# A change to a kernel

A Trainium2 kernel in raw Bass. Each change is traced through the code before it is run; then its result is given, and at the end why.

## The inputs

From the reference program:

~~~python
kernel_name = 'mk_xattn_ffn_d4_seqx_r8_1cff67'
~~~

The reference program's inputs, by name, type and shape:

~~~text
x: float32 [2, 256, 512]
ctx_4096: float32 [2, 512, 512]
mask_BxSxS2_ff0: float32 [2, 256, 512]
mask_SxS2_bk0: bool [256, 512]
L0_xattn_wq: float32 [512, 4096]
L0_xattn_wk: float32 [512, 1024]
L0_xattn_wv: float32 [512, 1024]
L0_xattn_wo: float32 [4096, 512]
L0_ffn_w12: float32 [1024, 512]
L0_ffn_b12: float32 [1024]
L0_ffn_w3: float32 [512, 512]
L0_ffn_b3: float32 [512]
L1_xattn_Wq: float32 [1536, 512]
L1_xattn_Wk: float32 [384, 512]
L1_xattn_Wv: float32 [384, 512]
L1_xattn_Wo: float32 [512, 1536]
L1_ffn_W_base: float32 [512, 512]
L1_ffn_b_base: float32 [512]
L1_ffn_W_router: float32 [8, 512]
L1_ffn_b_router: float32 [8]
L1_ffn_lora_A: float32 [8, 512, 16]
L1_ffn_lora_B: float32 [8, 16, 512]
L2_xattn_Wq: float32 [512, 4096]
L2_xattn_Wk: float32 [512, 512]
L2_xattn_Wv: float32 [512, 512]
L2_xattn_Wo: float32 [4096, 512]
L2_ffn_A: float32 [64, 16, 512]
L2_ffn_B: float32 [64, 512, 16]
L2_ffn_Wr: float32 [64, 512]
L3_xattn_w_q: float32 [512, 512]
L3_xattn_w_k: float32 [128, 512]
L3_xattn_w_v: float32 [128, 512]
L3_xattn_w_out: float32 [512, 512]
L3_ffn_W1: float32 [2048, 512]
L3_ffn_b1: float32 [2048]
L3_ffn_W2: float32 [512, 2048]
L3_ffn_b2: float32 [512]
~~~

## The kernel

This version passes the check below. Parts that the changes do not touch are left out, as marked.

~~~python
from contextlib import ExitStack
import numpy as np
import concourse.bass as bass
from concourse import mybir
ALU = mybir.AluOpType
ACT = mybir.ActivationFunctionType
AX = mybir.AxisListType
F32 = mybir.dt.float32
F32R = mybir.dt.float32r
BF16 = mybir.dt.bfloat16
U8 = mybir.dt.uint8
P = 128
B, SQ, SK, D = 2, 256, 512, 512
T = B * SQ
C = B * SK
DK = D // P
TT = T // P
HG = 4
NEG = -3.0e38
F32_MAX = 3.4028234663852886e38
MAGIC = 12582912.0
FFN_H = 2048
KB = 1024
class Layer:
    def __init__(self, name, groups, hd, self_keys, kv_every, rope):
        self.name, self.groups, self.hd, self.kv_every, self.rope = name, groups, hd, kv_every, rope
        self.self_keys = self_keys
        self.keys = SK + (SQ if self_keys else 0)
        self.kt = self.keys // P
        self.parts = 3 if self_keys else 2
        self.early = 2
        self.kv_tiles = 3 * self.parts
        self.kv_hi = 2 * self.parts
        self.pieces = [(0, 4), (4, 2)] if self_keys else [(0, 4)]
        self.scale = float(hd) ** -0.5
L0 = Layer("l0", 8, 128, False, 1, True)
L1 = Layer("l1", 4, 96, True, 1, False)
L2 = Layer("l2", 8, 128, True, 2, False)
# ... lines 39 to 47 stand in the diff
        base = nc.sbuf_base
        base = base() if callable(base) else base
        base = (base + 31) // 32 * 32
        def at(name, shape, dt, kb):
            return nc.alloc_sbuf_tensor_at(name, shape, dt, offset=base + int(kb * KB))
        def sem(name):
            return ctx.enter_context(nc.semaphore(name))
        x = at("x", [P, TT, D], F32, 0)
        xn = at("xn", [P, TT, D], F32, 8)
        xT = [at("xT_hi", [P, DK, T], F32R, 16), at("xT_lo", [P, DK, T], F32R, 24)]
        cT = [at("cT_hi", [P, DK, C], F32R, 32), at("cT_lo", [P, DK, C], F32R, 48)]
        W = {"q": [at("wq_hi", [P, 4, 512], F32R, 64), at("wq_lo", [P, 4, 512], F32R, 72)],
# ... lines 60 to 62 left out
        raw_kv = at("raw_kv", [P, 4, 256], F32, 112)
        RAW = {"q": raw_big, "o": raw_big, "kv": raw_kv}
        ident = at("ident", [P, P], F32, 116)
        st = at("st", [P, TT, 6], F32, 116.5)
# ... lines 67 to 70 left out
        one = at("one", [P, 1], F32, 117)
        nmax = at("nmax", [P, TILES], F32, 116.8125)
        rsum = at("rsum", [P, TILES], F32, 116.875)
        rinv = at("rinv", [P, TILES], F32, 116.9375)
        R0 = 117.5
# ... lines 76 to 80 left out
        def attention_space(l):
            s = Space()
            o = R0
            def take(name, shape, dt):
                nonlocal o
                size = int(np.prod(shape[1:])) * 4
                a = at(f"{l.name}_{name}", shape, dt, o)
                o += size / KB
                return a
            s.q = [[take(f"q{i}_{n}", [P, HG, T], F32R) for n in ("hi", "lo")] for i in range(2)]
            s.k = [take("k_hi", [P, B, l.keys], F32R), take("k_lo", [P, B, l.keys], F32R)]
            s.v = [take("v_hi", [P, B, l.kt, P], F32R), take("v_lo", [P, B, l.kt, P], F32R)]
            s.pt = [[take(f"pt{i}_{n}", [P, l.kt, SQ], F32R) for n in ("hi", "lo")] for i in range(2)]
            s.p = take("p", [P, 3, l.keys], F32)
            if l.rope:
                s.cos, s.sin = take("cos", [P, SK], F32), take("sin", [P, SK], F32)
                s.ra, s.rb = take("ra", [P, 2, 512], F32), take("rb", [P, 2, 512], F32)
# ... lines 98 to 116 stand in the diff
        f0_e = at("f0_e", [P, 2, 512], F32, R0 + 3)
        f0_s = at("f0_s", [P, 512], F32, R0 + 7)
        f0_g = at("f0_g", [P, 512], F32, R0 + 9)
        f_h = [at("f_h_hi", [P, 4, T], F32R, R0 + 11), at("f_h_lo", [P, 4, T], F32R, R0 + 19)]
# ... lines 121 to 170 left out
        ps_s = ctx.enter_context(nc.psum_tensor("ps_s", [P, 4, 512], F32))
        ps_t = [ctx.enter_context(nc.psum_tensor(f"ps_t{i}", [P, 512], F32)) for i in range(3)]
        ps_o = ctx.enter_context(nc.psum_tensor("ps_o", [P, 512], F32))
        turn_banks = [ps_t[0], ps_t[1], ps_t[2], ps_o]
        ring = [ps_s[:, i, :] for i in range(4)]
# ... lines 176 to 178 left out
        s_lay = sem("layer_consts_in")
# ... lines 180 to 183 left out
        s_xn = sem("xn_ready")
        w_in = {r: sem(f"w_{r}_in") for r in ("q", "kv", "o", "f")}
        w_rdy = {r: sem(f"w_{r}_split") for r in ("q", "kv", "o", "f")}
        g_full = sem("gemm_tile_full")
        g_hi = sem("gemm_tile_hi_out")
        g_free = sem("gemm_tile_out")
# ... lines 190 to 197 left out
        s_T = sem("probs_turned")
        s_thi = sem("turned_hi_out")
        s_tlo = sem("turned_lo_out")
        s_pv = sem("attention_out_ready")
        s_ohi = sem("attention_out_hi")
        s_olo = sem("attention_out_lo")
        s_rot = sem("rotation_parts")
        s_swap = sem("halves_swapped")
        s_qk = sem("rotated_operand_ready")
        s_nat = [sem("even_rows_in"), sem("odd_rows_in")]
        s_out = sem("stored")
        class Start:
            def __init__(self, g, hi, tile, piece, unit, q, kv, o):
                self.g, self.hi, self.tile, self.piece, self.unit = g, hi, tile, piece, unit
                self.q, self.kv, self.o = q, kv, o
        counts = {n: 0 for n in ("g", "hi", "tile", "piece", "unit", "q", "kv", "o")}
        START = {}
        def phase(name, **adds):
            START[name] = Start(**counts)
            for k, v in adds.items():
                counts[k] += v
        def attention_counts(l):
# ... lines 220 to 222 left out
            phase(l.name, g=8 * n + 2 * kv * parts, hi=4 * n + kv * parts, tile=n * TILES,
                  piece=n * TILES * len(l.pieces) + kv * parts, unit=n * UNITS, q=n, kv=kv, o=n)
        phase("ln0", g=4, hi=4)
        attention_counts(L0)
        phase("ln1", g=4, hi=4)
        phase("f0", g=8 + 4, hi=0, q=1, o=1)
        phase("ln2", g=4, hi=4)
        attention_counts(L1)
        phase("ln3", g=4, hi=4)
        phase("f1", g=4 + 4 + 1 + 4, hi=1, q=1, kv=1, o=1)
        phase("ln4", g=4, hi=4)
        attention_counts(L2)
# ... lines 235 to 241 stand in the diff
            pe.matmul(o, a[0], b[0], start=start, stop=False)
            pe.matmul(o, a[0], b[1], start=False, stop=False)
            return pe.matmul(o, a[1], b[0], start=False, stop=stop)
        def planes(t, *index):
            return [p[index] for p in t]
        def load(sp, role, n, src, before, parts=P, cols=512, tiles=4):
            if before is not None:
                sp.wait_ge(w_rdy[before[0]], before[1] * 8)
            sp.dma_start(RAW[role][0:parts, 0:tiles, 0:cols], src).then_inc(w_in[role], 16)
        def split(pool, role, n, used, piece, parts=P, cols=512):
            if piece == 0:
                pool.wait_ge(w_in[role], n * 16 + 16)
                if used is not None:
                    pool.wait_ge(g_full, used)
            w = RAW[role][0:parts, piece, 0:cols]
            hi = W[role][0][0:parts, piece, 0:cols]
            lo = W[role][1][0:parts, piece, 0:cols]
            pool.tensor_tensor(hi, w, one[0:parts, 0:1].to_broadcast([parts, cols]), ALU.mult).then_inc(w_rdy[role], 1)
            pool.wait_ge(w_rdy[role], n * 8 + (2 * piece + 1))
            pool.tensor_tensor(lo, w, hi.bitcast(F32), ALU.subtract).then_inc(w_rdy[role], 1)
        def split_all(pool, role, n, used, parts=P, cols=512):
            for piece in range(4):
                split(pool, role, n, used, piece, parts, cols)
        class Norm:
            def __init__(self, i):
                self.i, self.c = i, START[f"ln{i}"]
            def dve(self, e, link):
                if self.c.g:
                    e.wait_ge(g_free, self.c.g)
                for t in range(TT - 1 if self.c.g else 0, TT):
                    last = e.bn_stats(st[:, t, :], x[:, t, :])
                link(last)
                for t in range(TT):
                    last = e.bn_aggr(mv[:, t, :], st[:, t, :])
                link(last)
                e.tensor_scalar(veps[:, :], mv[:, :, 1], 1e-5, None, ALU.add).then_inc(s_ve, 1)
# ... lines 278 to 301 left out
        def hi_act(e, dst, src, g, scale=1.0):
            e.wait_ge(g_full, g + 1)
            e.activation(dst, src, ACT.Copy, scale=scale).then_inc(g_hi, 1)
        def lo_dve(e, dst, hi, src, hin, scale=1.0):
# ... lines 306 to 317 left out
        class Job:
            def __init__(self, n, kind, g, i, own, end):
                self.n, self.kind, self.g, self.i, self.own, self.end = n, kind, g, i, own, end
                self.width = SQ if own else 512
                self.hi = self.rope = self.stage = None
# ... lines 323 to 327 left out
        FIRST = {"l0": "k0 v0 q0 q1 q2 q3", "l1": "q0 k0 K0 q1 v0 V0 q2 q3", "l2": "q0 k0 K0 q1 v0 V0 q2 q3"}
        class Attention:
            def __init__(self, l, A, first_before, free=None):
                self.free = free
                self.l, self.s, self.c = l, SP[l.name], START[l.name]
                self.wkv, self.wq, self.wo = A[l.name + "_wkv"], A[l.name + "_wq"], A[l.name + "_wo"]
                self.first_before = first_before
                self.kvs = l.groups // l.kv_every
                self.N = l.groups * TILES
                self.place()
# ... lines 338 to 340 left out
                def job(name, g, slots):
                    kind, i = name[0].lower(), int(name[1])
                    j = Job(len(self.jobs), kind, g, i, name[0].isupper(), slots[-1])
                    self.jobs.append(j)
                    for part, k in enumerate(slots):
                        self.parts.setdefault(k, []).append((j, part))
                    self.ended.setdefault(j.end, []).append(j)
                    if kind == "v":
                        self.values.setdefault((j.end + 2) | 1, []).append(j)
# ... lines 350 to 389 left out
            def bank(self, j):
                return (ring[3], ps_t[2][:, :])[j.n % 2]
            def unit_at(self, k):
                return (k - 5) // 2 if k % 2 and 0 <= k - 5 < self.N else None
            def turned(self, tile):
                return self.c.piece + self.piece[tile, len(self.l.pieces) - 1] + 1
# ... lines 396 to 547 left out
                def take_turn_bank(p):
                    if p >= 2:
                        e.wait_ge(s_tlo, c.piece + p - 1)
                    return ps_t[p % 2]
# ... lines 552 to 733 left out
        def ring_of(n, c):
            return ring[(c.g + n) % 4]
        def turned(e, c, d, n=0):
            if n == 0:
                e.wait_ge(g_free, c.g - 3 + d)
        def take_bank(e, n, c):
            if c.g + n > 3:
                e.wait_ge(g_free, c.g + n - 3)
            return ring_of(n, c)
        def token_gemm(e, n, c, a, b, kts, width=512):
            for t in range(TT):
                o = take_bank(e, n + t, c)
                for k in kts:
                    if c is c1:
                        turned(e, c, k, n + t)
                    mm = passes(e, o[:, 0:width], a(k, t), b(k), k == kts[0], k == kts[-1])
                mm.then_inc(g_full, 1)
        def add_to_x(e, n, c, last=False):
            for t in range(TT):
                e.wait_ge(g_full, c.g + n + t + 1)
                e.tensor_tensor(x[:, t, :], ring_of(n + t, c), x[:, t, :], ALU.add).then_inc(g_free, 1)
                if last and t < TT - 1:
                    e.wait_ge(g_free, c.g + n + t + 1)
                    e.bn_stats(st[:, t, :], x[:, t, :])
# ... lines 758 to 764 left out
        s_f0e, s_f0s, s_f0hi, s_f0lo = (sem(f"f0_{n}") for n in ("exp", "bias_negated", "hi", "lo"))
# ... lines 766 to 854 left out
        def f1_dve(e, link):
# ... lines 856 to 867 left out
            for k in range(8):
                last = e.tensor_scalar(f1_zs[:, :, k:k + 1], f1_c[:, :, k:k + 1], -1.0, 1.0 / (k + 1), ALU.add, ALU.mult)
# ... lines 870 to 880 left out
        c2 = START["f2"]
# ... lines 882 to 920 left out
        def f2_act(e):
            for t in range(TT):
                e.wait_ge(s_f2m, 1)
                e.activation(f2_g[:, t, :], f2_s[:, t, :], ACT.Exp, bias=f2_nm[:, t:t + 1]).then_inc(s_f2e, 1)
            for half in range(2):
                turn_act(e, c2.g + 9 + 4 * half, c2.hi + 4 * half, f2_h[half], banks_at(c2.g + 9 + 4 * half))
        def f2_dve(e, link):
            e.wait_ge(s_f2r, 1)
            e.tensor_copy(f2_tok[0:64, 0, 0, :], ps_t[0][0:64, :]).then_inc(s_f2c, 1)
            e.wait_ge(g_full, c2.g + 1)
            e.tensor_copy(f2_s[:, :, :].rearrange("p t k -> p (t k)"), ring_of(0, c2)[:, 0:256]).then_inc(g_free, 1)
            e.wait_ge(g_free, c2.g + 1)
            for src, k, dst in ((f2_s, 0, f2_a), (f2_a, 1, f2_b)):
                for t in range(TT):
                    last = e.max(f2_m[:, t, k, :], src[:, t, :])
                link(last)
                for t in range(TT):
                    last = e.match_replace(dst[:, t, :], f2_m[:, t, k, :], src[:, t, :], -F32_MAX)
                link(last)
            e.tensor_scalar(f2_nm[:, :], f2_m[:, :, 0, 0], -1.0, None, ALU.mult).then_inc(s_f2m, 1)
# ... lines 941 to 945 left out
            for t in range(TT):
                last = e.tensor_scalar(f2_g[:, t, :], f2_g[:, t, :], f2_r[:, t:t + 1], 2.0, ALU.mult, ALU.mult)
            link(last)
            for half in range(2):
                for t in range(TT):
                    n = 1 + 4 * half + t
                    e.wait_ge(g_full, c2.g + n + 1)
                    e.tensor_tensor(f2_tok[:, half, t, :].rearrange("p (k r) -> p k r", r=16),
                                    ring_of(n, c2).rearrange("p (k r) -> p k r", r=16),
                                    f2_g[:, t, 32 * half:32 * half + 32].unsqueeze(2).to_broadcast([P, 32, 16]),
                                    ALU.mult).then_inc(g_free, 1)
            for half in range(2):
# ... lines 958 to 1164 stand in the diff
                                         "x_int", "summed", "masks", "magnitude", "magnitude_used", "hi", "lo", "used", "h_int", "acc", "finished")}
        scale_bank = [ps_t[2][:, :], ps_o[:, :]]
        def f3_sp(e):
# ... lines 1168 to 1171 left out
            def load_chunk(cc):
                role = "qo"[cc % 2]
# ... lines 1174 to 1180 stand in the diff
            load_chunk(1)
            e.wait_ge(g_full, cf.g - 4)
            e.dma_start(q_b2[:, :], A["f3_b2"]).then_inc(s_lay, 16)
            e.wait_ge(g_full, cf.g)
            rows_in(1)
            rows_in(2)
            load_chunk(2)
# ... lines 1188 to 1194 left out
            for t in range(TT):
                e.wait_ge(s4["finished"], t + 1)
# ... lines 1197 to 1202 stand in the diff
                if cc >= 6:
                    e.wait_ge(s4["used"], 4 * (cc - 5))
                split_all(e, "qo"[cc % 2], (cf.q, cf.o)[cc % 2] + cc // 2, cf.g - 4)
        def f3_pe(e):
            e.wait_ge(g_free, cf.g)
            e.wait_ge(s4["x_outliers"], 1)
            def turn_rows(cc):
                e.wait_ge(s4["rows_int"], cc + 1)
                for part in range(2):
                    n = 2 * cc + part
# ... lines 1213 to 1221 left out
                    mm.then_inc(s4["turned"], 1)
            def turn_largest(which):
                if which == 0:
                    e.wait_ge(s4["largest"], 1)
# ... lines 1226 to 1230 left out
            def spread(which):
                e.wait_ge(s4["diag"], which + 1)
# ... lines 1233 to 1323 left out
        def f3_dve(e, link):
# ... lines 1325 to 1432 left out
            for t in range(TT):
                last = e.tensor_tensor(x[:, t, :], ring[t], x[:, t, :], ALU.add)
# ... lines 1435 to 1447 left out
        def _(e):
# ... lines 1449 to 1467 left out
        def _(e):
# ... lines 1469 to 1473 left out
            for d in range(DK):
                e.wait_ge(s_chi, d + 1)
                e.tensor_tensor(cT[1][:, d, :], craw[:, d, :], cT[0][:, d, :].bitcast(F32), ALU.subtract).then_inc(s_csplit, 1)
# ... lines 1477 to 1501 left out
        def _(e):
# ... lines 1503 to 1510 left out
            f1_pe(e)
            norms[4].pe(e)
# ... lines 1513 to 1518 stand in the diff
            f3_pe(e)
        @block.scalar
        def _(e):
            norms[0].act(e)
            e.wait_ge(s_ctx, 16)
            for d in range(DK):
                e.activation(cT[0][:, d, :], craw[:, d, :], ACT.Copy).then_inc(s_chi, 1)
# ... lines 1526 to 1541 left out
        def _(e):
            links = [0]
            def link(ins):
                links[0] += 1
                ins.then_inc(s_link, 1)
                e.wait_ge(s_link, links[0])
# ... lines 1548 to 1610 left out
    a["l3_wkv"] = np.concatenate([groups(wk.T, 2), groups(i["L3_xattn_w_v"].T, 2)], -1)
# ... lines 1612 to 1614 left out
    lo = (np.arange(128) % 32 >= 16).astype(np.float32)
# ... lines 1616 to 1623 left out
def kernel(**inputs):
# ... lines 1625 to 1631 left out
    A = {k[3:]: nc.dram_tensor(k, v.shape, _mybir.dt.from_np(v.dtype), kind="ExternalInput").ap() for k, v in arrays.items()}
# ... lines 1633 to 1636 left out
~~~

## The check

Each version is built for the chip and then run in the instruction-level simulator with its race detector on. The run must end, and the outputs must be finite and agree with the reference within bounds. A version can fail by a data race, a semaphore race, a deadlock, NaN or inf, wrong values, a read of memory that it has not written, or a refusal by the build. The simulator fills memory that was never written with NaN and refuses most reads of bytes that still belong to an earlier tile.

## Change 1, to the kernel above

~~~diff
--- before.py
+++ after.py
@@ -39,9 +39,6 @@
 TILES = 2 * B * HG
 UNITS = B * HG
 PIPE = TILES + 4
-L3_TILES = 4 * 16
-L3_UNITS = L3_TILES // 2
-L3_PIPE = L3_TILES + 5
 def program(nc, A, out):
     ctx = ExitStack()
     with ctx:
@@ -98,19 +95,23 @@
                 s.mask = take("mask", [P, TT, SK], F32)
             return s
         SP = {l.name: attention_space(l) for l in (L0, L1, L2)}
-        l3x = at("l3_x", [P, 4, T], F32R, R0)
-        l3v = at("l3_v", [P, C // P, 4, 2, 16], F32R, R0 + 8)
-        l3pt = [[at(f"l3_pt{i}_{n}", [P, 4, SQ], F32R, R0 + 12 + 8 * i + 4 * j) for j, n in enumerate(("hi", "lo"))]
+        l3x = [at(f"l3_x{i}", [P, 4, SQ], F32R, R0 + 4 * i) for i in range(2)]
+        l3pt = [[at(f"l3_pt{i}_{n}", [P, 4, SQ], F32R, R0 + 8 + 8 * i + 4 * j) for j, n in enumerate(("hi", "lo"))]
                 for i in range(2)]
-        l3p = at("l3_p", [P, 4, SK], F32, R0 + 28)
-        l3mask = at("l3_mask", [P, 2, SK], F32, R0 + 36)
-        l3m8 = at("l3_m8", [P, 2, SK], U8, R0 + 40)
-        l3sel = at("l3_sel", [P, 2], F32, R0 + 41)
-        l3ot = [at(f"l3_ot_{n}", [P, 4, T], F32R, R0 + 42 + 8 * j) for j, n in enumerate(("hi", "lo"))]
-        l3y = [[at(f"l3_y{g}_{n}", [P, C], F32R, R0 + 58 + 8 * g + 4 * j) for j, n in enumerate(("hi", "lo"))]
-               for g in range(4)]
-        l3t = at("l3_t", [P, 2, 512], F32R, 8)
-        l3k = at("l3_k", [P, 2, 512], F32, 12)
+        l3p = at("l3_p", [P, 6, SK], F32, R0 + 24)
+        l3ot = [at(f"l3_ot_{n}", [P, 4, T], F32R, R0 + 36 + 8 * j) for j, n in enumerate(("hi", "lo"))]
+        l3rb = at("l3_rb", [P, 2, 2, P], F32, R0 + 52)
+        l3v = [at(f"l3_v{i}", [P, 4, 640], F32R, R0 + 54 + 10 * i) for i in range(2)]
+        l3mask = at("l3_mask", [P, 2, SK], F32, R0 + 74)
+        l3y = [[at(f"l3_y{i}_{n}", [P, SK], F32R, R0 + 78 + 4 * i + 2 * j) for j, n in enumerate(("hi", "lo"))]
+               for i in range(2)]
+        l3o = at("l3_o", [P, 2, SQ], F32, R0 + 86)
+        l3r = at("l3_r", [P, 2, SQ], F32, R0 + 88)
+        l3sel = at("l3_sel", [P, 2], F32, 117.25)
+        l3selq = at("l3_selq", [P, 1], F32, 117.28125)
+        l3vs = at("l3_vs", [P, 2, 512], F32, 8)
+        l3t = at("l3_t", [P, 2, SQ], F32R, 12)
+        l3m8 = at("l3_m8", [P, 2, SK], U8, 14)
         f_rowb = at("f_rowb", [P, 512], F32, R0)
         f0_b12 = at("f0_b12", [P, 8], F32, R0 + 2)
         f0_nb = at("f0_nb", [P, 8], F32, R0 + 2.25)
@@ -235,7 +236,7 @@
         phase("ln5", g=4, hi=4)
         phase("f2", g=1 + 8 + 8 + 4, hi=8, q=2, kv=1, o=1)
         phase("ln6", g=4, hi=4)
-        phase("l3", g=2 * (2 + 2 + 2 + 4 + 4), hi=2 * (2 + 2 + 4), q=2, kv=2, o=2)
+        phase("l3", q=2, kv=2, o=2)
         phase("ln7", g=4, hi=4)
         phase("f3", q=4, o=4)
         def passes(pe, o, a, b, start, stop):
@@ -958,207 +959,344 @@
                 turn_dve(e, c2.g + 9 + 4 * half, c2.hi + 4 * half, f2_h[half], banks_at(c2.g + 9 + 4 * half))
             add_to_x(e, 17, c2, True)
         c3 = START["l3"]
-        s3 = {n: sem(f"l3_{n}") for n in ("S", "max", "exp", "rec", "scl", "T", "thi", "tlo", "pv", "ohi", "olo", "zero")}
-        L3_G = 14
+        s3 = {n: sem(f"l3_{n}") for n in ("S", "max", "exp", "rec", "T", "thi", "tlo", "pv", "scaled", "ohi", "olo", "zero", "sel",
+                                         "job_full", "job_hi", "job_out")}
+        N3 = 4 * 32
+        class Job3:
+            def __init__(self, n, kind, blk, i, slots):
+                self.n, self.kind, self.blk, self.i, self.slots, self.end = n, kind, blk, i, slots, slots[-1]
+                self.hi = None
+            def bank(self):
+                if self.n < 4 or self.n == 5:
+                    return ring[self.n % 4 if self.n < 4 else 0]
+                return ring[0] if self.n == L3_JOBS - 1 else ps_t[2][:, :]
+        def l3_plan():
+            jobs = []
+            def job(kind, blk, i, *slots):
+                jobs.append(Job3(len(jobs), kind, blk, i, slots))
+            def queries(blk, first, step):
+                for m in range(4):
+                    s = first + step * m
+                    job("q", blk, m, s, s, s + 1, s + 1)
+            job("k", 0, 0, -6, -6, -6, -6)
+            job("v", 0, 0, -5, -5, -5, -5)
+            for m in range(4):
+                job("q", 0, m, *([m - 4] * 4))
+            job("v", 1, 0, 0, 2, 4, 6)
+            job("k", 1, 0, 8, 10, 12, 14)
+            queries(1, 16, 4)
+            for blk in (2, 3):
+                s = 32 * (blk - 1)
+                job("k", blk, 0, s, s + 1, s + 2, s + 4)
+                job("o", blk - 2, 0, s + 8, s + 9, s + 10, s + 12)
+                job("o", blk - 2, 1, s + 14, s + 15, s + 16, s + 18)
+                queries(blk, s + 20, 3)
+            job("o", 2, 0, 104, 106, 108, 110)
+            job("o", 2, 1, 112, 114, 116, 118)
+            job("o", 3, 0, 128, 129, 130, 134)
+            job("o", 3, 1, 131, 132, 133, 134)
+            for i, j in enumerate(j for j in jobs if j.kind in "kq"):
+                j.hi = i
+            return jobs
+        jobs3 = l3_plan()
+        L3_JOBS = len(jobs3)
+        find3 = {(j.kind, j.blk, j.i): j for j in jobs3}
+        slots3 = range(-4, 136)
+        steps3, ended3 = {}, {}
+        for j in jobs3:
+            for part, k in enumerate(j.slots):
+                steps3.setdefault(k, []).append((j, part))
+            ended3.setdefault(j.end, []).append(j)
+        pieces3, piece_at3, lo_count3 = [], {}, []
+        for k in slots3:
+            if (k + 2) % 32 == 0 and k + 2 < N3:
+                piece_at3["v", (k + 2) // 32] = len(pieces3)
+                pieces3.append("v")
+            if k % 8 == 2 and 0 <= k - 10 < N3:
+                piece_at3["r", (k - 10) // 8] = len(pieces3)
+                pieces3.append("r")
+            if 0 <= k - 2 < N3:
+                piece_at3["t", k - 2] = len(pieces3)
+                pieces3.append("t")
+        for p in range(len(pieces3)):
+            lo_count3.append(sum(x != "r" for x in pieces3[:p + 1]))
+        def l3_tile(i):
+            return i // 32, i // 8 % 4, i // 2 % 4, i % 2
         def l3_sp(e):
-            load(e, "kv", c3.kv, A["l3_wkv"][0], ("kv", c3.kv), cols=192)
+            e.wait_ge(w_rdy["kv"], 8 * c3.kv)
+            e.dma_start(raw_kv[:, :, 0:192], A["l3_wkv"][0]).then_inc(w_in["kv"], 16)
+            e.dma_start(raw_kv[:, :, 192:256], A["l3_wkv"][1][:, :, 128:192]).then_inc(w_in["kv"], 16)
             load(e, "q", c3.q, A["l3_wq"][0], ("q", c3.q))
-            e.wait_ge(g_full, c3.g - 4)
+            e.wait_ge(g_full, c2.g)
             e.dma_start(l3m8[:, :, :], A["l3_mask"]).then_inc(s_lay, 16)
             e.dma_start(l3sel[:, :], A["l3_sel"]).then_inc(s_lay, 16)
-            load(e, "kv", c3.kv + 1, A["l3_wkv"][1], ("kv", c3.kv + 1), cols=192)
+            e.wait_ge(w_rdy["kv"], 8 * (c3.kv + 1))
+            e.dma_start(raw_kv[:, :, 0:128], A["l3_wkv"][1][:, :, 0:128]).then_inc(w_in["kv"], 16)
             load(e, "o", c3.o, A["l3_wo"][0], ("q", c3.q + 1))
             load(e, "q", c3.q + 1, A["l3_wq"][1], ("o", c3.o + 1))
             load(e, "o", c3.o + 1, A["l3_wo"][1], ("q", c3.q + 2))
+        def l3_split_kv(e, which, cols):
+            e.wait_ge(w_in["kv"], 16 * c3.kv + (32 if which == 0 else 48))
+            for piece in range(4):
+                w = raw_kv[:, piece, 0:cols]
+                hi, lo = W["kv"][0][:, piece, 0:cols], W["kv"][1][:, piece, 0:cols]
+                e.tensor_tensor(hi, w, one[:, 0:1].to_broadcast([P, cols]), ALU.mult).then_inc(w_rdy["kv"], 1)
+                e.wait_ge(w_rdy["kv"], 8 * (c3.kv + which) + 2 * piece + 1)
+                e.tensor_tensor(lo, w, hi.bitcast(F32), ALU.subtract).then_inc(w_rdy["kv"], 1)
         def l3_pool_first(e):
-            for g in range(4):
-                if g == 2:
-                    split_all(e, "kv", c3.kv, c2.g + 1, cols=192)
-                    e.wait_ge(g_full, c3.g - 4)
-                for y in range(2):
-                    e.memset(l3y[g][y][:, :].bitcast(F32), 0.0).then_inc(s3["zero"], 1)
+            e.wait_ge(g_full, c2.g + 1)
+            l3_split_kv(e, 0, 256)
+            for par in range(2):
+                e.memset(l3v[par][:, :, :].rearrange("p t c -> p (t c)").bitcast(F32), 0.0).then_inc(s3["zero"], 1)
         def l3_pool(e):
             split_all(e, "q", c3.q, c3.g - 4)
-            split_all(e, "o", c3.o, c3.g - 4)
-            split_all(e, "kv", c3.kv + 1, c3.g + 4, cols=192)
-            for G in range(2):
-                if G == 1:
-                    split_all(e, "o", c3.o + 1, c3.g + L3_G)
-                for i in range(L3_TILES):
-                    e.wait_ge(s3["rec"], G * L3_TILES + i + 1)
-                    e.tensor_tensor(l3p[:, i % 4, :], l3p[:, i % 4, :], rinv[:, i % TILES:i % TILES + 1].to_broadcast([P, SK]),
-                                    ALU.mult).then_inc(s3["scl"], 1)
-                    if i % 16 == 8:
-                        split(e, "q", c3.q + 1 + G, c3.g + L3_G * G + 10, i // 16)
-        def l3_tile(i):
-            return i // 16, i // 4 % 4, i // 2 % 2, i % 2
-        def l3_out(u):
-            return ring[1][:, 0:SQ] if u % 2 else ps_o[:, 0:SQ]
+            for k in slots3:
+                if k == 0:
+                    split_all(e, "o", c3.o, None)
+                if k == 16:
+                    e.wait_ge(s3["job_full"], find3["k", 1, 0].n + 1)
+                    l3_split_kv(e, 1, 128)
+                if k == 33:
+                    e.wait_ge(s3["job_full"], find3["q", 1, 3].n + 1)
+                if 33 <= k < 37:
+                    split(e, "q", c3.q + 1, None, k - 33)
+                if k == 86:
+                    e.wait_ge(s3["job_full"], find3["o", 1, 1].n + 1)
+                if 86 <= k < 90:
+                    split(e, "o", c3.o + 1, None, k - 86)
+                if k % 8 == 5 and 0 <= k - 13 < N3:
+                    u = (k - 13) // 8
+                    blk, m, _, _ = l3_tile(8 * u)
+                    b = blk % 2
+                    hi, lo = [a[:, m, b * SQ:(b + 1) * SQ] for a in l3ot]
+                    e.wait_ge(s3["scaled"], u + 1)
+                    if blk >= 2:
+                        e.wait_ge(s3["job_full"], find3["o", blk - 2, 1].n + 1)
+                    e.tensor_tensor(hi, l3o[:, u % 2, :], one[:, 0:1].to_broadcast([P, SQ]), ALU.mult).then_inc(s3["ohi"], 1)
+                    e.wait_ge(s3["ohi"], u + 1)
+                    e.tensor_tensor(lo, l3o[:, u % 2, :], hi.bitcast(F32), ALU.subtract).then_inc(s3["olo"], 1)
+        def l3_project(e, j, part):
+            if part == 0 and j.n >= 4:
+                e.wait_ge(s3["job_out"], {4: 0, 5: 1, L3_JOBS - 1: j.n - 1}.get(j.n, j.n) or 1)
+            o = j.bank()
+            if j.kind == "o":
+                if part == 0:
+                    e.wait_ge(w_rdy["o"], 8 * (c3.o + j.blk // 2 + 1))
+                e.wait_ge(s3["olo"], 4 * j.blk + part + 1)
+                t = 2 * (j.blk % 2) + j.i
+                mm = passes(e, o, planes(l3ot, slice(None), part, slice(t * P, (t + 1) * P)),
+                            planes(W["o"], slice(None), part, slice(None)), part == 0, part == 3)
+            elif j.kind == "q":
+                b = j.blk % 2
+                if part == 0:
+                    e.wait_ge(w_rdy["q"], 8 * (c3.q + j.blk // 2 + 1))
+                if j.n == 2:
+                    turned(e, c3, part)
+                mm = passes(e, o[:, 0:SQ], planes(W["q"], slice(None), part, slice(j.i * P, (j.i + 1) * P)),
+                            planes(xT, slice(None), part, slice(b * SQ, (b + 1) * SQ)), part == 0, part == DK - 1)
+            else:
+                b = j.blk % 2
+                if part == 0:
+                    e.wait_ge(w_rdy["kv"], 8 * (c3.kv + 1 + (j.kind == "k" and j.blk >= 2)))
+                c = P if j.kind == "v" else 0
+                mm = passes(e, o, planes(W["kv"], slice(None), part, slice(c, c + P)),
+                            planes(cT, slice(None), part, slice(b * SK, (b + 1) * SK)), part == 0, part == DK - 1)
+            if part == 3:
+                mm.then_inc(s3["job_full"], 1)
+        def l3_pe_first(e):
+            for j in jobs3[0:2]:
+                for part in range(4):
+                    if part == 0:
+                        last = c3.g - 8
+                        e.wait_ge(g_free, last + (j.n - last) % 4 + 1)
+                    l3_project(e, j, part)
         def l3_pe(e):
-            for G in range(2):
-                n = L3_G * G
-                e.wait_ge(w_rdy["kv"], 8 * (c3.kv + G + 1))
-                for lo, hi in ((0, P), (P, 192)):
-                    for b in range(B):
-                        o = take_bank(e, n, c3)
-                        for d in range(DK):
-                            mm = passes(e, o[0:hi - lo, :], planes(W["kv"], slice(None), d, slice(lo, hi)),
-                                        planes(cT, slice(None), d, slice(b * SK, (b + 1) * SK)), d == 0, d == DK - 1)
-                        mm.then_inc(g_full, 1)
-                        n += 1
-                for b in range(B):
-                    o = take_bank(e, n, c3)
-                    e.wait_ge(g_free, c3.g + n - 1)
+            def take_turn_bank(p):
+                if p >= 2:
+                    if pieces3[p - 2] == "r":
+                        e.wait_ge(s3["thi"], p - 1)
+                    else:
+                        e.wait_ge(s3["tlo"], lo_count3[p - 2])
+                return ps_t[p % 2]
+            def scores(quad):
+                blk, m, g0, _ = l3_tile(4 * quad)
+                if quad % 2 == 0:
+                    e.wait_ge(s3["job_out"], find3["q", blk, m].n + 1)
+                if quad == 0:
+                    e.wait_ge(s3["job_out"], 6)
+                if quad:
+                    e.wait_ge(s3["max"], 4 * quad)
+                for qt in range(2):
+                    for y in range(2):
+                        for gi in range(2):
+                            r = slice(32 * (g0 + gi), 32 * (g0 + gi) + 32)
+                            mm = e.matmul(ring[2 * gi + qt], l3x[blk % 2][r, m, qt * P:(qt + 1) * P], l3y[blk % 2][y][r, :],
+                                          start=y == 0, stop=y == 1)
+                            if y == 1:
+                                mm.then_inc(s3["S"], 1)
+            def attend(u):
+                blk, m, g, _ = l3_tile(2 * u)
+                if u % 16 == 0:
+                    e.wait_ge(s3["tlo"], lo_count3[piece_at3["v", blk]])
+                e.wait_ge(s3["tlo"], lo_count3[piece_at3["t", 2 * u + 1]])
+                if g == 0 and u:
+                    e.wait_ge(s3["scaled"], u // 4)
+                for k in range(4):
+                    for y in range(2):
+                        mm = e.matmul(ps_o[:, 0:SQ], l3v[blk % 2][:, k, g * P:(g + 1) * P], l3pt[u % 2][y][:, k, :],
+                                      start=g == 0 and k == 0 and y == 0, stop=g == 3 and k == 3 and y == 1)
+                mm.then_inc(s3["pv"], 1)
+            for k in slots3:
+                if (k + 2) % 32 == 0 and k + 2 < N3:
+                    blk = (k + 2) // 32
+                    o = take_turn_bank(piece_at3["v", blk])
+                    r = slice(64 * (blk // 2), 64 * (blk // 2) + 64)
+                    e.wait_ge(s3["job_out"], find3["v", blk % 2, 0].n + 1)
                     for t in range(4):
-                        mm = e.transpose(o[:, t * 64:(t + 1) * 64], l3k[0:64, b, t * P:(t + 1) * P], ident[0:64, 0:64])
-                    mm.then_inc(g_full, 1)
-                    n += 1
-                e.wait_ge(w_rdy["q"], 8 * (c3.q + G + 1))
-                for m in range(4):
-                    o = take_bank(e, n, c3)
-                    for d in range(DK):
-                        turned(e, c3, d, G + m)
-                        mm = passes(e, o, planes(W["q"], slice(None), d, slice(m * P, (m + 1) * P)),
-                                    planes(xT, slice(None), d, slice(None)), d == 0, d == DK - 1)
-                    mm.then_inc(g_full, 1)
-                    n += 1
-                e.wait_ge(g_free, c3.g + n)
-                k0, u0 = G * L3_TILES, G * L3_UNITS
-                for i in range(L3_PIPE):
-                    if i < L3_TILES:
-                        m, g, b, qt = l3_tile(i)
-                        if i >= 2:
-                            e.wait_ge(s3["max"], k0 + i - 1)
-                        for y in range(2):
-                            mm = e.matmul(ring[i % 2 * 2], l3x[:, m, b * SQ + qt * P:b * SQ + (qt + 1) * P],
-                                          l3y[g][y][:, b * SK:(b + 1) * SK], start=y == 0, stop=y == 1)
-                        mm.then_inc(s3["S"], 1)
-                    if i >= 6 and i % 2 == 0:
-                        u = (i - 6) // 2
-                        b = u % B
-                        e.wait_ge(s3["tlo"], k0 + 2 * u + 2)
-                        if u >= 2:
-                            e.wait_ge(s3["olo"], u0 + u - 1)
-                        for k in range(4):
-                            for y in range(2):
-                                mm = e.matmul(l3_out(u), l3v[:, b * 4 + k, :, :, :].rearrange("p g a d -> p (g a d)"),
-                                              l3pt[u % 2][y][:, k, :], start=k == 0 and y == 0, stop=k == 3 and y == 1)
-                        mm.then_inc(s3["pv"], 1)
-                    j = i - 3
-                    if 0 <= j < L3_TILES:
-                        e.wait_ge(s3["scl"], k0 + j + 1)
-                        if k0 + j >= 3:
-                            e.wait_ge(s3["tlo"], k0 + j - 2)
-                        for k in range(4):
-                            mm = e.transpose(ps_t[j % 3][:, k * P:(k + 1) * P], l3p[:, j % 4, k * P:(k + 1) * P], ident[:, :])
-                        mm.then_inc(s3["T"], 1)
-                e.wait_ge(s3["olo"], u0 + L3_UNITS)
-                e.wait_ge(w_rdy["o"], 8 * (c3.o + G + 1))
-                token_gemm(e, n, c3, lambda k, t: planes(l3ot, slice(None), k, slice(t * P, (t + 1) * P)),
-                           lambda k: planes(W["o"], slice(None), k, slice(None)), range(4))
-        def l3_ot(u, y):
-            m, g, b, _ = l3_tile(2 * u)
-            return l3ot[y][32 * g:32 * g + 32, m, b * SQ:(b + 1) * SQ]
+                        mm = e.transpose(o[:, t * 64:(t + 1) * 64], l3vs[r, blk % 2, t * P:(t + 1) * P], ident[r, r])
+                    mm.then_inc(s3["T"], 1)
+                if k % 8 == 2 and 0 <= k - 10 < N3:
+                    u = (k - 10) // 8
+                    o = take_turn_bank(piece_at3["r", u])
+                    e.wait_ge(s3["rec"], u + 1)
+                    for qt in range(2):
+                        mm = e.transpose(o[:, qt * P:(qt + 1) * P], l3rb[:, u % 2, qt, :], ident[:, :])
+                    mm.then_inc(s3["T"], 1)
+                if k % 2 and 0 <= k - 5 < N3:
+                    attend((k - 5) // 2)
+                for j, part in steps3.get(k, ()):
+                    l3_project(e, j, part)
+                if 0 <= k - 2 < N3:
+                    i = k - 2
+                    o = take_turn_bank(piece_at3["t", i])
+                    e.wait_ge(s3["exp"], i + 1)
+                    for kk in range(4):
+                        mm = e.transpose(o[:, kk * P:(kk + 1) * P], l3p[:, i % 6, kk * P:(kk + 1) * P], ident[:, :])
+                    mm.then_inc(s3["T"], 1)
+                if k % 4 == 3 and k + 1 < N3:
+                    scores((k + 1) // 4)
         def l3_act(e):
-            e.wait_ge(s3["zero"], 8)
-            for G in range(2):
-                n = c3.g + L3_G * G
-                for b in range(B):
-                    e.wait_ge(g_full, n + b + 1)
-                    for g in range(4):
-                        last = e.activation(l3y[g][0][32 * g:32 * g + 32, b * SK:(b + 1) * SK],
-                                            ring[(n + b) % 4][32 * g:32 * g + 32, :], ACT.Copy)
-                    last.then_inc(g_hi, 1)
-                n += 4
-                for b in range(B):
-                    hi_act(e, l3v[:, b * 4:b * 4 + 4, :, 0, :],
-                           ring[(n + b) % 4][:, 0:256].rearrange("p (t g d) -> p t g d", t=4, d=16), n + b)
-                n += 2
-                for m in range(4):
-                    if m >= 2:
-                        e.wait_ge(g_free, n + m - 1)
-                    hi_act(e, l3t[:, m % 2, :], ring[(n + m) % 4], n + m, 0.25)
-                k0, u0 = G * L3_TILES, G * L3_UNITS
-                for i in range(L3_PIPE + 1):
-                    if i >= 7 and i % 2 == 1:
-                        u = (i - 7) // 2
-                        g = u // B % 4
-                        e.wait_ge(s3["pv"], u0 + u + 1)
-                        e.activation(l3_ot(u, 0), l3_out(u)[32 * g:32 * g + 32, :], ACT.Copy).then_inc(s3["ohi"], 1)
-                    j = i - 3
-                    if 0 <= j < L3_TILES:
-                        u = j // 2
-                        e.wait_ge(s3["T"], k0 + j + 1)
-                        if u >= 2:
-                            e.wait_ge(s3["pv"], u0 + u - 1)
-                        e.activation(l3pt[u % 2][0][:, :, j % 2 * P:(j % 2 + 1) * P],
-                                     ps_t[j % 3][:, :].rearrange("p (k q) -> p k q", q=P), ACT.Copy).then_inc(s3["thi"], 1)
-                    if i < L3_TILES:
-                        c = i % TILES
-                        e.wait_ge(s3["max"], k0 + i + 1)
-                        e.activation(l3p[:, i % 4, :], l3p[:, i % 4, :], ACT.Exp, bias=nmax[:, c:c + 1], scale=-1.0,
-                                     accum_out=rsum[:, c:c + 1]).then_inc(s3["exp"], 1)
+            def job_out(j):
+                e.wait_ge(s3["job_full"], j.n + 1)
+                if j.kind == "k":
+                    if j.blk >= 2:
+                        e.wait_ge(s3["S"], 32 * (j.blk - 1))
+                    e.activation(l3y[j.blk % 2][0][:, :], j.bank(), ACT.Copy).then_inc(s3["job_hi"], 1)
+                elif j.kind == "q":
+                    if j.hi >= 2:
+                        e.wait_ge(s3["job_out"], jobs3[j.n - 2].n + 1)
+                    e.activation(l3t[:, j.hi % 2, :], j.bank()[:, 0:SQ], ACT.Copy, scale=l3selq[:, 0:1]).then_inc(s3["job_hi"], 1)
+            e.wait_ge(s3["sel"], 1)
+            e.wait_ge(s3["zero"], 2)
+            job_out(jobs3[0])
+            for k in slots3:
+                for p in [piece_at3["v", (k + 1) // 32]] if (k + 1) % 32 == 0 and k + 1 < N3 else ():
+                    blk = (k + 1) // 32
+                    e.wait_ge(s3["T"], p + 1)
+                    if blk >= 2:
+                        e.wait_ge(s3["pv"], 16 * (blk - 1))
+                    e.activation(l3v[blk % 2][:, :, :].rearrange("p t (g c) -> p t g c", c=160)[:, :, :, 0:16],
+                                 ps_t[p % 2][:, 0:256].rearrange("p (t g d) -> p t g d", t=4, d=16), ACT.Copy).then_inc(s3["thi"], 1)
+                if k % 8 == 3 and 0 <= k - 11 < N3:
+                    u = (k - 11) // 8
+                    p = piece_at3["r", u]
+                    e.wait_ge(s3["T"], p + 1)
+                    if u >= 2:
+                        e.wait_ge(s3["scaled"], u - 1)
+                    e.activation(l3r[:, u % 2, :], ps_t[p % 2][:, 0:SQ], ACT.Copy).then_inc(s3["thi"], 1)
+                if 0 <= k - 3 < N3:
+                    i = k - 3
+                    p, u = piece_at3["t", i], i // 2
+                    e.wait_ge(s3["T"], p + 1)
+                    if u >= 2:
+                        e.wait_ge(s3["pv"], u - 1)
+                    e.activation(l3pt[u % 2][0][:, :, i % 2 * P:(i % 2 + 1) * P],
+                                 ps_t[p % 2][:, :].rearrange("p (k q) -> p k q", q=P), ACT.Copy).then_inc(s3["thi"], 1)
+                for j in ended3.get(k - 1, ()):
+                    job_out(j)
+                if 0 <= k < N3:
+                    c = k % TILES
+                    e.wait_ge(s3["max"], k + 1)
+                    if k >= TILES:
+                        e.wait_ge(s3["rec"], k // 8 - 1)
+                    e.activation(l3p[:, k % 6, :], l3p[:, k % 6, :], ACT.Exp, bias=nmax[:, c:c + 1], scale=-1.0,
+                                 accum_out=rsum[:, c:c + 1]).then_inc(s3["exp"], 1)
         def l3_dve(e, link):
+            def job_out(j):
+                if j.kind == "k":
+                    e.wait_ge(s3["job_hi"], j.hi + 1)
+                    y = l3y[j.blk % 2]
+                    e.tensor_tensor(y[1][:, :], j.bank(), y[0][:, :].bitcast(F32), ALU.subtract).then_inc(s3["job_out"], 1)
+                elif j.kind == "q":
+                    e.wait_ge(s3["job_hi"], j.hi + 1)
+                    e.scalar_tensor_tensor(out=l3x[j.blk % 2][:, j.i, :], in0=j.bank()[:, 0:SQ], scalar=l3sel[:, 0:1],
+                                           in1=l3t[:, j.hi % 2, :].bitcast(F32), op0=ALU.mult, op1=ALU.add)\
+                        .then_inc(s3["job_out"], 1)
+                elif j.kind == "v":
+                    e.wait_ge(s3["job_full"], j.n + 1)
+                    e.tensor_copy(l3vs[:, j.blk, :], j.bank()).then_inc(s3["job_out"], 1)
+                else:
+                    t = 2 * (j.blk % 2) + j.i
+                    e.wait_ge(s3["job_full"], j.n + 1)
+                    if j.blk >= 2:
+                        e.wait_ge(s3["job_out"], find3["o", j.blk - 2, j.i].n + 1)
+                    e.tensor_tensor(x[:, t, :], j.bank(), x[:, t, :], ALU.add).then_inc(s3["job_out"], 1)
+                    if j.blk >= 2 and t < TT - 1:
+                        e.wait_ge(s3["job_out"], j.n + 1)
+                        e.bn_stats(st[:, t, :], x[:, t, :])
+            def largest(i):
+                _, _, _, qt = l3_tile(i)
+                c = i % TILES
+                e.wait_ge(s3["S"], i // 4 * 4 + (1, 3, 3, 4)[i % 4])
+                if i >= 6:
+                    e.wait_ge(s3["T"], piece_at3["t", i - 6] + 1)
+                e.tensor_tensor_reduce(out=l3p[:, i % 6, :], in0=ring[i % 4], in1=l3mask[:, qt, :],
+                                       scale=-1.0, scalar=F32_MAX, op0=ALU.add, op1=ALU.min,
+                                       accum_out=nmax[:, c:c + 1]).then_inc(s3["max"], 1)
             e.wait_ge(s_lay, LAY["l3"])
+            e.tensor_scalar(l3selq[:, 0:1], l3sel[:, 1:2], 0.25, None, ALU.mult).then_inc(s3["sel"], 1)
             link(e.tensor_scalar(l3mask[:, :, :], l3m8[:, :, :], -1.0, -NEG, ALU.add, ALU.mult))
-            e.wait_ge(s3["zero"], 8)
-            for G in range(2):
-                n = L3_G * G
-                h0 = c3.hi + 8 * G
-                for b in range(B):
-                    e.wait_ge(g_hi, h0 + b + 1)
-                    for g in range(4):
-                        y = [a[32 * g:32 * g + 32, b * SK:(b + 1) * SK] for a in l3y[g]]
-                        last = e.tensor_tensor(y[1], ring_of(n + b, c3)[32 * g:32 * g + 32, :], y[0].bitcast(F32), ALU.subtract)
-                    last.then_inc(g_free, 1)
-                n += 2
-                for b in range(B):
-                    e.wait_ge(g_full, c3.g + n + b + 1)
-                    e.tensor_copy(l3k[0:64, b, :], ring_of(n + b, c3)[0:64, :]).then_inc(g_free, 1)
-                n += 2
-                for b in range(B):
-                    e.wait_ge(g_hi, h0 + 2 + b + 1)
-                    e.tensor_tensor(l3v[:, b * 4:b * 4 + 4, :, 1, :],
-                                    ring_of(n + b, c3)[:, 0:256].rearrange("p (t g d) -> p t g d", t=4, d=16),
-                                    l3v[:, b * 4:b * 4 + 4, :, 0, :].bitcast(F32), ALU.subtract).then_inc(g_free, 1)
-                n += 2
-                for m in range(4):
-                    e.wait_ge(g_hi, h0 + 4 + m + 1)
-                    link(e.tensor_scalar(l3k[:, m % 2, :], ring_of(n + m, c3), l3sel[:, 0:1], None, ALU.mult))
-                    e.scalar_tensor_tensor(out=l3x[:, m, :], in0=l3t[:, m % 2, :].bitcast(F32), scalar=l3sel[:, 1:2],
-                                           in1=l3k[:, m % 2, :], op0=ALU.mult, op1=ALU.add).then_inc(g_free, 1)
-                n += 4
-                k0, u0 = G * L3_TILES, G * L3_UNITS
-                for i in range(L3_PIPE + 1):
-                    if i < L3_TILES:
-                        m, g, b, qt = l3_tile(i)
-                        c = i % TILES
-                        e.wait_ge(s3["S"], k0 + i + 1)
-                        if k0 + i >= 4:
-                            e.wait_ge(s3["T"], k0 + i - 3)
-                        e.tensor_tensor_reduce(out=l3p[:, i % 4, :], in0=ring[i % 2 * 2], in1=l3mask[:, qt, :],
-                                               scale=-1.0, scalar=F32_MAX, op0=ALU.add, op1=ALU.min,
-                                               accum_out=nmax[:, c:c + 1]).then_inc(s3["max"], 1)
-                    j = i - 1
-                    if 0 <= j < L3_TILES:
-                        c = j % TILES
-                        e.wait_ge(s3["exp"], k0 + j + 1)
-                        if k0 + j >= TILES:
-                            e.wait_ge(s3["scl"], k0 + j + 1 - TILES)
-                        e.reciprocal(rinv[:, c:c + 1], rsum[:, c:c + 1]).then_inc(s3["rec"], 1)
-                    if i >= 7 and i % 2 == 1:
-                        u = (i - 7) // 2
-                        g = u // B % 4
-                        e.wait_ge(s3["ohi"], u0 + u + 1)
-                        e.tensor_tensor(l3_ot(u, 1), l3_out(u)[32 * g:32 * g + 32, :], l3_ot(u, 0).bitcast(F32),
-                                        ALU.subtract).then_inc(s3["olo"], 1)
-                    j = i - 3
-                    if 0 <= j < L3_TILES:
-                        pt = [a[:, :, j % 2 * P:(j % 2 + 1) * P] for a in l3pt[j // 2 % 2]]
-                        e.wait_ge(s3["thi"], k0 + j + 1)
-                        e.tensor_tensor(pt[1], ps_t[j % 3][:, :].rearrange("p (k q) -> p k q", q=P), pt[0].bitcast(F32),
-                                        ALU.subtract).then_inc(s3["tlo"], 1)
-                add_to_x(e, n, c3, G == 1)
+            job_out(jobs3[0])
+            job_out(jobs3[1])
+            for k in slots3:
+                if k % 8 == 1 and 0 <= k - 9 < N3:
+                    u = (k - 9) // 8
+                    c = u % 2 * 8
+                    e.wait_ge(s3["exp"], 8 * u + 8)
+                    if u >= 2:
+                        e.wait_ge(s3["T"], piece_at3["r", u - 2] + 1)
+                    link(e.reciprocal(rinv[:, c:c + 8], rsum[:, c:c + 8]))
+                    for qt in range(2):
+                        last = e.tensor_copy(l3rb[:, u % 2, qt, :].rearrange("p (g r) -> p g r", r=32),
+                                             rinv[:, c:c + 8].rearrange("p (g t) -> p g t", t=2)[:, :, qt].unsqueeze(2)
+                                             .to_broadcast([P, 4, 32]))
+                    last.then_inc(s3["rec"], 1)
+                if 0 <= k < N3 and k % 4 != 3:
+                    largest(k)
+                    if k % 4 == 2:
+                        largest(k + 1)
+                for p in [piece_at3["v", (k + 1) // 32]] if (k + 1) % 32 == 0 and k + 1 < N3 else ():
+                    v = l3v[(k + 1) // 32 % 2][:, :, :].rearrange("p t (g c) -> p t g c", c=160)
+                    e.wait_ge(s3["thi"], p + 1)
+                    e.tensor_tensor(v[:, :, :, 16:32], ps_t[p % 2][:, 0:256].rearrange("p (t g d) -> p t g d", t=4, d=16),
+                                    v[:, :, :, 0:16].bitcast(F32), ALU.subtract).then_inc(s3["tlo"], 1)
+                if 0 <= k - 3 < N3:
+                    i = k - 3
+                    p = piece_at3["t", i]
+                    pt = [a[:, :, i % 2 * P:(i % 2 + 1) * P] for a in l3pt[i // 2 % 2]]
+                    e.wait_ge(s3["thi"], p + 1)
+                    e.tensor_tensor(pt[1], ps_t[p % 2][:, :].rearrange("p (k q) -> p k q", q=P), pt[0].bitcast(F32),
+                                    ALU.subtract).then_inc(s3["tlo"], 1)
+                if k % 8 == 4 and 0 <= k - 12 < N3:
+                    u = (k - 12) // 8
+                    e.wait_ge(s3["pv"], 4 * u + 4)
+                    e.wait_ge(s3["thi"], piece_at3["r", u] + 1)
+                    if u >= 2:
+                        e.wait_ge(s3["olo"], u - 1)
+                    e.tensor_tensor(l3o[:, u % 2, :], ps_o[:, 0:SQ], l3r[:, u % 2, :], ALU.mult).then_inc(s3["scaled"], 1)
+                for j in ended3.get(k - 1, ()):
+                    job_out(j)
+            e.wait_ge(s3["job_out"], L3_JOBS)
         cf = START["f3"]
         s4 = {n: sem(f"f3_{n}") for n in ("rows_rounded", "rows_int", "turned", "turned_out", "x_outliers", "out_full", "x_magnitude",
                                          "out_kept", "int_full", "int_out", "row_full", "row_out", "largest", "diag",
@@ -1174,7 +1312,7 @@
                 src = A["f3_w1"][cc] if cc < 4 else A["f3_w2"][cc - 4]
                 before = ("o", cf.o + cc // 2) if role == "q" else ("q", cf.q + cc // 2 + 1)
                 load(e, role, (cf.q if role == "q" else cf.o) + cc // 2, src, before)
-            e.wait_ge(g_full, c3.g + L3_G + 4)
+            e.wait_ge(s3["job_full"], find3["k", 3, 0].n + 1)
             e.dma_start(q_b1[:, :], A["f3_b1"]).then_inc(s_lay, 16)
             rows_in(0)
             load_chunk(0)
@@ -1197,6 +1335,7 @@
                 e.dma_start(out[t // 2, t % 2 * P:(t % 2 + 1) * P, :], x[:, t, :]).then_inc(s_out, 16)
             e.wait_ge(s_out, 16 * TT)
         def f3_pool(e):
+            e.wait_ge(s3["job_full"], L3_JOBS)
             for cc in range(1, 8):
                 if 2 <= cc < 6:
                     e.wait_ge(s4["out_full"], 4 * (cc - 1))
@@ -1513,6 +1652,7 @@
             a2.pe(e)
             norms[5].pe(e)
             f2_pe(e)
+            l3_pe_first(e)
             norms[6].pe(e)
             l3_pe(e)
             norms[7].pe(e)
~~~

### Trace

1. The diff in order.
 - Constants: the `L3_TILES`, `L3_UNITS` and `L3_PIPE` constants go.
 - SBUF: the `l3*` buffers are re-placed. `l3vs` sits at 8, `l3t` at 12, `l3m8` at 14, `l3sel`/`l3selq` at 117.25, and the rest from R0 to R0+90.
 - Counts: phase `l3` adds nothing to `g` or `hi`.
 - `l3_*`: rewritten with `Job3`, slots -4..135, pieces on `ps_t[0]`/`ps_t[1]`, and semaphores `job_full`, `job_hi`, `job_out`, `sel`, `scaled`.
 - `f3_sp` and `f3_pool`: gates move to `job_full`.
 - PE block: `l3_pe_first(e)` is placed before `norms[6].pe(e)`.

2. SBUF places. `l3_p` is 6*512*4 = 12 KiB, R0+24..36. `l3_ot` takes 36..52, `l3_rb` 52..54, `l3_v` 54..74, `l3_mask` 74..78, `l3_y` 78..86, `l3_o` 86..88, `l3_r` 88..90. The old layout ended at R0+90 too, so there is no growth. `l3sel` at 117.25 is 8 bytes (0.0078 KiB) and `l3selq` begins at 117.28125, so those two are disjoint. Lines 67 to 70, which place other small buffers, are left out.

3. The low region. `xn = at("xn", [P, TT, D], F32, 8)` is 4*512*4 = 8 KiB, bytes 8..16 KiB; tile 3 is 14..16. `l3vs` (4 KiB) is 8..12, `l3t` (2*256*4 = 2 KiB) is 12..14, and `l3m8` (1024 one-byte elements) is 14..15. So `l3m8` shares bytes with `xn[:, 3, 0:256]`. In the old code `l3m8` was at R0+40, outside `xn`.

4. When is `l3m8` filled? `e.wait_ge(g_full, c2.g)` replaces `e.wait_ge(g_full, c3.g - 4)`. `c2 = START["f2"]`, so reaching c2.g means that the four transposed tiles of `ln5` are full. `ln6` follows `f2`: its four tiles run from c2.g+21 to c2.g+24, and c3.g = c2.g+25 minus nothing more than the printed adds. Summing: f2 adds 1+8+8+4 = 21, ln6 adds 4, so c3.g = c2.g+25. The old gate was c2.g+21; the new one is c2.g.

5. Does an earlier wait on the SP queue delay that DMA past `ln6`'s use of `xn`? The preceding lines wait on `w_rdy["kv"]` 8*c3.kv and, through `load(e, "q", c3.q, ..., ("q", c3.q))`, on `w_rdy["q"]` 8*c3.q. Those are splits of the `f2` weights, done during or before f2. Neither waits on anything of `ln6`. The SP queue may therefore start the DMA while f2 runs, and nothing printed holds it until the normalised rows are consumed.

6. Does `ln6` wait for the DMA? `s_lay` is awaited as `LAY["l3"]` only at the head of `l3_dve`, before `l3mask` is made. The body of `Norm` past its statistics is in lines left out, but `s_xn` is named "xn_ready", and the norm's transposes feed `xT`, so `xn` is the buffer a norm writes. Nothing printed puts the `l3_mask` DMA on either side of that write. If the DMA lands first, the norm overwrites the mask before `link(e.tensor_scalar(l3mask[:, :, :], l3m8[:, :, :], ...))` reads it; if it lands late, it damages `xn` tile 3 under the transposes. Either way it is an unordered pair of writes at 14..15 KiB.

7. The kv loads. Two DMAs add 16 each to `w_in["kv"]` and the split waits for c3.kv*16+32, which is the full count for both; the third is issued after `w_rdy["kv"]` 8*(c3.kv+1) and awaited as 48. The full counts match the Trainium skill's rule on DMA semaphores (DMA page): only a complete count says that data landed. This place closes.

8. Job banks. Jobs 0..3 use `ring[0..3]`, job 4 `ps_t[2]`, job 5 `ring[0]`, then `ps_t[2]`, except the last job, which uses `ring[0]`. In `l3_project`, job 4 gets `0 or 1` = 1, job 5 gets 1, job 6 gets 6, and the last job gets n-1. Those numbers assume that `job_out` equals the number of jobs evacuated.

9. Does `job_out` count that way? DVE calls `job_out(jobs3[0])` and `job_out(jobs3[1])`, then loops over `slots3 = range(-4, 136)` with `for j in ended3.get(k - 1, ())`. `ended3` is filled from all of `jobs3`. Job 1 is `job("v", 0, 0, -5, -5, -5, -5)`, so `ended3[-5] = [job 1]`, and k = -4 asks for -5. Job 1 is evacuated a second time with a second increment. Job 0, at -6, is not reached again. Values: job 0 gives 1, job 1 gives 2, the repeat 3, job 2 gives 4, job 3 gives 5, job 4 gives 6, job 5 gives 7. On ACT a repeated v job only waits, so it is harmless there.

10. Which wait is met too early? `scores(0)` runs on PE at k = -1, after job 5's four parts, with `e.wait_ge(s3["job_out"], 6)`. Value 6 now comes with job 4. The matmuls of quad 0 write `ring[2 * gi + qt]`, that is `ring[0]` first, and `ring[0]` holds job 5. ACT's copy into `l3t` and DVE's `scalar_tensor_tensor` from `ring[0]` happen at k = 0. Quad 0 has no `max` wait, and the other wait is 3. So PE may overwrite `ring[0]` while ACT or DVE reads it. The Trainium skill's PSUM page says two engines on one bank and quadrant at the same time raise an error and spoil the read. Nothing orders these accesses.

11. Other rings, briefly. `largest(i)` waits S of quad*4 + (1, 3, 3, 4). The y==1 matmuls increment in the order (qt 0, gi 0), (qt 0, gi 1), (qt 1, gi 0), (qt 1, gi 1), hence banks 0, 2, 1, 3; tiles 0..3 read banks 0..3, needing 1, 3, 2, 4. All are covered. `l3p` has six slots and waits for the transpose of tile i-6. `attend` holds `ps_o` until `scaled` u//4. These close.

12. `l3v` is zeroed through `zero` 2, awaited by ACT before its first write. DVE's lo write follows ACT's `thi`, so it is ordered after the zeroing. `f3_sp` now waits for job `k,3` in `job_full`, and `f3_pool` for `L3_JOBS`; both counts come from PE, which issues each job's last matmul in job order, o3,0 and o3,1, both at slot 134, included. No cycle appears.

13. Weighing. The `l3m8` DMA against `ln6`'s `xn` is met earliest, and the `ring[0]` overwrite in `scores(0)` follows, its wait short by one job because of the duplicated increment. Both are unordered accesses to the same memory. The finite wrong values that could follow come after detection. The forecast is a data race.

Verdict before the run: it fails with a data race (chance of passing: 4 in 100).

### Result

The version failed with a data race.

~~~text
RaceCondition: Single-core race (core 0)
WRITE(xn_50) without proper synchronization with prior op WRITE(l3_m8_144) that updates layer_consts_in to 128, but this WRITE only waited on layer_consts_in >= 112. The prior op is SDMA packets on HWDGE queue of SP (qSPDynamicHW) engines 0,1,2,3,4,5,6,7,8,9,10,11,12,13,14,15 (#80 on engine 0).
Prior Instruction I-362 :  SP DMACopy wait:S[gemm_tile_full]>=305 out=[dt.uint8@l3_m8_144_set:[[1024, 128], [1, 1024]]] in=[dt.uint8@in_l3_mask_set:[[1024, 128], [1, 1024]]] queue=qSPDynamicHW mode=Copy oob_is_err=True cce_op=AluOpType.bypass single_packet=False ant_dge_precooked=True  update:S[layer_consts_in]+=16
Current Instruction I-25588 : DVE TensorScalarPtr out=[dt.float32@xn_50_set+1536:[[2048, 128], [1, 512]]] in=[dt.float32@x_49_set+1536:[[2048, 128], [1, 512]], dt.float32@mv_65_set+6:[[8, 128], [1, 1]], dt.float32@rstd_67_set+3:[[4, 128], [1, 1]]] op0=AluOpType.subtract reverse0=False op1=AluOpType.mult reverse1=False apply_transpose=False is_tensor_scalar_addr=False is_scalar_tensor_tensor=False is_tensor_tensor_scan=False negate_second_output=False  update:S[xn_ready]++1
~~~

## Trying a fix

Steps 3 to 6 hold: `l3_m8_144` took layer_consts_in from 112 to 128 after gemm_tile_full 305, `c2.g`; I-25588 writes `xn_50` tile 3. The DMA must follow `c3.g`. Steps 9 and 10 also need correct counts and banks; `cf.g - 4` no longer means that `l3` ended.

~~~diff
--- before.py
+++ after.py
@@ -968,6 +968,6 @@
                 self.hi = None
             def bank(self):
-                if self.n < 4 or self.n == 5:
-                    return ring[self.n % 4 if self.n < 4 else 0]
+                if self.n < 4:
+                    return ring[self.n]
                 return ring[0] if self.n == L3_JOBS - 1 else ps_t[2][:, :]
         def l3_plan():
@@ -1028,5 +1028,5 @@
             e.dma_start(raw_kv[:, :, 192:256], A["l3_wkv"][1][:, :, 128:192]).then_inc(w_in["kv"], 16)
             load(e, "q", c3.q, A["l3_wq"][0], ("q", c3.q))
-            e.wait_ge(g_full, c2.g)
+            e.wait_ge(g_full, c3.g)
             e.dma_start(l3m8[:, :, :], A["l3_mask"]).then_inc(s_lay, 16)
             e.dma_start(l3sel[:, :], A["l3_sel"]).then_inc(s_lay, 16)
@@ -1078,5 +1078,5 @@
         def l3_project(e, j, part):
             if part == 0 and j.n >= 4:
-                e.wait_ge(s3["job_out"], {4: 0, 5: 1, L3_JOBS - 1: j.n - 1}.get(j.n, j.n) or 1)
+                e.wait_ge(s3["job_out"], {4: 1, L3_JOBS - 1: j.n - 1}.get(j.n, j.n))
             o = j.bank()
             if j.kind == "o":
@@ -1124,5 +1124,5 @@
                     e.wait_ge(s3["job_out"], find3["q", blk, m].n + 1)
                 if quad == 0:
-                    e.wait_ge(s3["job_out"], 6)
+                    e.wait_ge(s3["job_out"], 4)
                 if quad:
                     e.wait_ge(s3["max"], 4 * quad)
@@ -1258,5 +1258,4 @@
             link(e.tensor_scalar(l3mask[:, :, :], l3m8[:, :, :], -1.0, -NEG, ALU.add, ALU.mult))
             job_out(jobs3[0])
-            job_out(jobs3[1])
             for k in slots3:
                 if k % 8 == 1 and 0 <= k - 9 < N3:
@@ -1318,5 +1317,5 @@
             load_chunk(0)
             load_chunk(1)
-            e.wait_ge(g_full, cf.g - 4)
+            e.wait_ge(s3["job_full"], L3_JOBS)
             e.dma_start(q_b2[:, :], A["f3_b2"]).then_inc(s_lay, 16)
             e.wait_ge(g_full, cf.g)
~~~

At `c3.g` the transposes of `ln6` have read `xn`. Job 1 now counts once. Alone, that would deadlock: `scores(0)` would await job 5, which DVE evacuates after `largest(0)`. So job 5 moves to `ps_t[2]` after job 4, and quad 0 awaits only the four ring jobs. The `q_b2` gate again follows all of `l3`. Every later job starts after its predecessor's evacuation slot. Left-out placements and `f3` waits remain the main risk; a pass is more likely than not. Chance of passing: 66 in 100.

The patched version deadlocked.

~~~text
DeadlockException: Deadlock detected!
simulate(): machine quiescent with 52 timeline(s) still parked — deadlock:
  core 0 I-16286: parked on DeviceAcquire { device: Engine { engine: PE, component: WAIT_STAGE }, role: OTHER, parts: DeviceParts { mask: 65535, mode: 0 } }
  core 0 I-16286: parked on SemWait { wait: SyncWait { sync_type: semaphore, id: 113, ant_name: Some("w_q_split"), wait_mode: sem_ge_imm, wait_value: Some(216), wait_reg: None }, receive_overhead_ns: 29 }
  core 0 I-16287: parked on DeviceAcquire { device: Engine { engine: PE, component: WAIT_STAGE }, role: OTHER, parts: DeviceParts { mask: 65535, mode: 0 } }
  core 0 I-16288: parked on DeviceAcquire { device: Engine { engine: PE, component: WAIT_STAGE }, role: OTHER, parts: DeviceParts { mask: 65535, mode: 0 } }
[cut]
~~~

### A second try, on top of the first

The run shows the first faults gone: it reaches a deadlock that they hid. The message, cut after four parked timelines, has PE at I-16286 waiting for `w_q_split` 216, which is 8*27. The printed phases give q = 8+1+4+1+8+2 = 24 for `c3.q` and 26 for `cf.q`, so PE likely wants the first `f3` chunk. `f3_pool` splits chunks 1 to 7 only. The removed loop split chunk 0: `split(e, "q", c3.q + 1 + G, ...)` with G = 1 is set `c3.q + 2`, which equals `cf.q`. The rewritten `l3_pool` stops at `c3.q + 1`, so the count ends at 208. The repair restores that split in `l3_pool`, where it stood, after the last query job has read `W["q"]`.

~~~diff
--- before.py
+++ after.py
@@ -1065,4 +1065,8 @@
                 if 86 <= k < 90:
                     split(e, "o", c3.o + 1, None, k - 86)
+                if k == 98:
+                    e.wait_ge(s3["job_full"], find3["q", 3, 3].n + 1)
+                if 98 <= k < 102:
+                    split(e, "q", c3.q + 2, None, k - 98)
                 if k % 8 == 5 and 0 <= k - 13 < N3:
                     u = (k - 13) // 8
~~~

The last query job ends at slot 94 and the `o` split, which the chunk 0 load awaits, at slot 89, so slots 98 to 101 can proceed without a cycle. Four pieces add 8 and bring `w_q_split` to 216; SP can then issue `load_chunk(1)`. Numbers of `l3` and the left-out `f3` waits, whose old `g_full` gates may now pass early, are still untested, but the missing count is accounted for exactly. Chance of passing: 77 in 100.

The patched version passed the check.

The pass confirms the later mask gate and the restored chunk 0 split together; the bank move, job count and `q_b2` gate were not tested alone, and the patched version was not run on a chip. The patch cures, giving up the mask load's overlap with `f2` and `ln6`. "Every later job starts after its predecessor's evacuation slot" is false: job 29 starts at 131, before job 28 ends. The sum 24 for `c3.q` guesses at lines 220 to 222.

## Why change 1 failed

For the race, the deciding rule comes from the code: a load has to be ordered after the earlier uses of the bytes it lands on, and the later uses of those bytes after the load. Before the change the mask lay at `R0 + 40`, outside `xn`, so its gate did not have to know about the norm.

For the deadlock that it hid, the rule is that each count a wait asks for needs its increments. The removed loop of `l3_pool` supplied the first `f3` split.

A chip could be harmed by the race. The Trainium skill's DMA page says only the full count means that the data landed. A mask landing first is overwritten by the norm before `l3mask` is made; one landing after that write and before the transposes read tile 3 spoils `xn`.

The trace in hindsight. Steps 3 to 6 decided the race, and the message settles step 6's open order; the norm's body was left out there.

Step 9 holds in its counts for DVE; on ACT job 1 is not repeated, since ACT calls only `job_out(jobs3[0])` before its loop. Step 10 is partly false: "Nothing orders these accesses". At k = 0 DVE runs `largest(0)`, which waits S >= 1, before `job_out` of job 5, so DVE always reads the already overwritten `ring[0]`; only ACT's read is unordered. Dropping the repeated count while keeping the wait for 6 would instead deadlock, since that wait would need job 5 out. The patched version gives job 5 `ps_t[2]` and waits for 4.

Step 12 is false where "No cycle appears" is taken to mean that nothing blocks: a wait whose increments are missing blocks without a cycle. In the failing version no printed line splits the weights numbered `c3.q + 2`. `load_chunk(1)` waits for `w_rdy["q"]` at 8*(cf.q+1), and the first try's run ended in a deadlock with PE parked on that semaphore. The patched version adds the split.

To carry over. When a buffer moves onto another's bytes and its load's gate moves earlier, list every other reader and writer of those bytes and find what orders each against the load. When a block is removed, check which increments later waits took from it. When a surplus increment is removed, check whether a wait was met only through it.
